# A change to a kernel

A Trainium2 kernel in raw Bass. Each change is traced through the code before it is run; then its result is given, and at the end why.

## The inputs

The reference program's inputs, by name, type and shape:

~~~text
x: float32 [8, 64, 256]
ctx_1024: float32 [8, 1024, 256]
mask_BxSxS2_ik1: int32 [8, 64, 1024]
L0_xattn_w_q: float32 [256, 256]
L0_xattn_w_k: float32 [256, 256]
L0_xattn_w_v: float32 [256, 256]
L0_xattn_w_o: float32 [256, 256]
L0_xattn_b_q: float32 [256]
L0_xattn_b_k: float32 [256]
L0_xattn_b_v: float32 [256]
L0_xattn_b_o: float32 [256]
L0_attn_log_dt: float32 [256, 1]
L0_attn_inv_w_real: float32 [256, 16]
L0_attn_w_imaginary: float32 [256, 16]
L0_attn_B: float32 [256, 16, 2]
L0_attn_P: float32 [1, 256, 16, 2]
L0_attn_C: float32 [256, 16, 2]
L0_attn_D: float32 [256]
L0_ffn_keys: float32 [16, 256]
L0_ffn_w1: float32 [16, 1024, 256]
L0_ffn_b1: float32 [16, 1024]
L0_ffn_w2: float32 [16, 256, 1024]
L0_ffn_b2: float32 [16, 256]
L0_ffn_rw: float32 [16, 256]
L0_ffn_rb: float32 [16]
L1_xattn_gamma: float32 [256]
L1_xattn_beta: float32 [256]
L1_attn_W_in: float32 [1024, 256]
L1_attn_W_out: float32 [256, 512]
L1_attn_W_sB: float32 [16, 512]
L1_attn_W_sC: float32 [16, 512]
L1_attn_W_sD1: float32 [128, 512]
L1_attn_W_sD2: float32 [512, 128]
L1_attn_conv_w: float32 [512, 1, 4]
L1_attn_conv_b: float32 [512]
L1_attn_A_param: float32 [512, 16]
L1_attn_D_param: float32 [512]
L1_ffn_gate_w: float32 [8, 256]
L1_ffn_wg: float32 [8, 128, 256]
L1_ffn_wu: float32 [8, 128, 256]
L1_ffn_wd: float32 [8, 256, 128]
L1_ffn_sg: float32 [128, 256]
L1_ffn_su: float32 [128, 256]
L1_ffn_sd: float32 [256, 128]
~~~

## The kernel

This version passes the check below. Parts that the changes do not touch are left out, as marked.

~~~python
from contextlib import ExitStack
import concourse.bass as bass
import numpy as np
from concourse import mybir
F32 = mybir.dt.float32
F32R = mybir.dt.float32r
I32 = mybir.dt.int32
ACT = mybir.ActivationFunctionType
ALU = mybir.AluOpType
AX = mybir.AxisListType
P = 128
B, S, D = 8, 64, 256
KEYS = 1024
TOK = B * S
# ... lines 15 to 19 left out
PAIRS, PAIR_W = HPC // 2, 2 * DH
EPS = 1e-5
NSTATE, MODES = 16, 5
E0, TOP0, F0 = 16, 4, 1024
FC = F0 // P
# ... lines 25 to 29 left out
EW = 2 * DC * F0
UNITS = FC
OVER = E0 - 1
TILES = E0 + OVER
WB, HB, YB = 5, 4, 4
# ... lines 35 to 39 left out
SPREAD_AT = tuple(UNITS * i + u for i, u in ((2, 4), (3, 0), (3, 4)))
X_PIECES = (HOT, HOT + 4, 16, TILES)
GS = 2
# ... lines 43 to 46 left out
SPLIT1_AT = {GROUPS * m + g: 3 * (m - 1) + i for m in (1, 2) for i, g in enumerate((1, 4, 6))}
# ... lines 48 to 50 left out
WINDOW = P + P // 2
KEY_TURN = ((0, 1, 1), (1, 0, 0), (1, 0, 1), (1, 1, 0))
UNITS1 = CC * GROUPS
HELD_BANKS, Y_BANK, GATE_BANK = (0, 2), 2, 3
# ... lines 55 to 62 left out
UP_BANKS, LAST_UP_BANKS, DOWN_BANKS, TURN_BANK = (0, 1, 7, 3), (0, 1, 7), (4, 5), 6
# ... lines 64 to 66 left out
FRONT = (TC - 1) * P
STACKS = D // 64
STAGE_AT, PHASE_AT, PLAN_END = 51 * 1024, 83 * 1024, 207 * 1024
def columns(widths):
    at, out = 0, {}
    for name, width in widths:
        out[name] = (at, at + width)
        at += width
    return out, at
# ... lines 76 to 106 left out
def build(nc, d, out):
    ctx = ExitStack()
    with ctx:
# ... lines 110 to 115 left out
        place = {"common": base, "stage": base + STAGE_AT, "phase": base + PHASE_AT}
        ends = {"common": place["stage"], "stage": place["phase"], "phase": base + PLAN_END}
        def sb(region, name, shape, dt=F32):
            width = int(np.prod(shape[1:])) * 4
            at = place[region]
            place[region] = at + -(-width // 64) * 64
            assert place[region] <= ends[region], (name, region, place[region] - ends[region])
            return nc.alloc_sbuf_tensor_at(name, shape, dt, offset=at)
# ... lines 124 to 128 left out
        X = sb("common", "X", [P, TC, D])
# ... lines 130 to 143 left out
        raw_at = [place["stage"], place["stage"] + EW * 4]
        staged = [sb("stage", f"raw{k + 1}", [P, EW]) for k in range(2)]
        place["stage"] = base + STAGE_AT
# ... lines 147 to 150 left out
        top = place["phase"]
        ctx_raw = sb("phase", "ctx_raw", [P, DC, KEYS])
        w_kv = [[sb("phase", f"w_{n}_{part_of}", [P, DC, width], F32R) for part_of in ("hi", "lo")]
                for n, width in (("k", DC * WINDOW), ("v", D))]
        k_part = [sb("phase", f"k_{n}", [P, DC, KEYS], F32R) for n in ("hi", "lo")]
        V = [sb("phase", f"V{k}", [P, KC, D]) for k in range(2)]
        probs = [sb("phase", f"probs{k}", [P, KEYS]) for k in range(2)]
        probsT = [sb("phase", f"probsT{k}", [P, KC, PAIRS, P]) for k in range(DC)]
        w_k = [of[:].rearrange("p i (c n) -> p i c n", c=DC) for of in w_kv[0]]
        heads = sb("phase", "heads", [P, 2])
        bq = sb("phase", "bq", [P, DC])
        bk = sb("phase", "bk", [P, 2, DC])
        q_part = [sb("phase", f"q_{n}", [P, DC, TOK], F32R) for n in ("hi", "lo")]
        q_heads = [sb("phase", f"q_heads_{n}", [P, 2, DC, 2, S], F32R) for n in ("hi", "lo")]
        negmax_raw = [sb("phase", f"negmax_raw{k}", [P, 1]) for k in range(2)]
        negmax = [sb("phase", f"negmax{k}", [P, 1]) for k in range(2)]
        sums = [sb("phase", f"sums{k}", [P, PAIRS]) for k in range(DC)]
        inv_sums = [sb("phase", f"inv_sums{k}", [P, PAIRS]) for k in range(DC)]
        inv_diag = sb("phase", "inv_diag", [P, PAIRS, P])
        own = sb("phase", "own", [P, 2, S])
        attn = sb("phase", "attn", [P, DC, P])
        s4 = {n: sb("phase", "s4_" + n, [P, DC * NSTATE]) for n in ("wr", "wi", "ew")}
        s4v = sb("phase", "s4_v", [P, 7, DC * NSTATE])
        s4t = sb("phase", "s4_t", [P, DC * NSTATE])
        s4g = [sb("phase", f"s4_g{k}", [P, MODES, DC * NSTATE]) for k in range(6)]
        s4p = sb("phase", "s4_p", [P, 8, MODES * DC, NSTATE])
        s4s = sb("phase", "s4_s", [P, 14, MODES, DC])
        s4dt = sb("phase", "s4_dt", [P, DC])
        s4l = [sb("phase", f"s4_l{k}", [P, B, DC, MODES]) for k in range(2)]
        place["phase"] = top
        tap_diag = sb("phase", "tap_diag", [P, DC, B, P])
        raw_at += [place["phase"] + EW * 4 * k for k in range(3)]
        raw_at = raw_at[-1:] + raw_at[:-1]
        raw = staged + [sb("phase", f"raw{k % WB}", [P, EW]) for k in range(3, WB + 1)]
        raw = raw[-1:] + raw[:-1]
        mid_at = place["phase"]
        mid_hi = [sb("phase", f"mid_hi{k}", [P, P], F32R) for k in range(HB)]
        mid_lo = [sb("phase", f"mid_lo{k}", [P, P], F32R) for k in range(HB)]
        mid = [nc.alloc_sbuf_tensor_at(f"mid{k}", [P, P], F32, offset=mid_at + k * P * 4) for k in range(HB)]
        xT = [sb("phase", f"xT{k}", [P, DC, P]) for k in range(2)]
        y_tile = [sb("phase", f"y_tile{k}", [P, D]) for k in range(YB)]
        logits = sb("phase", "logits", [P, TC, E0])
        sumsq = sb("phase", "sumsq", [P, TC])
        largest = sb("phase", "largest", [P, TC, 8])
        above = sb("phase", "above", [P, TC, E0])
        tied = sb("phase", "tied", [P, TC, E0])
        more = sb("phase", "more", [P, TC])
        rb = sb("phase", "rb", [P, E0])
        best = sb("phase", "best", [P, TC])
        gate = sb("phase", "gate", [P, TC, E0])
        gateT = sb("phase", "gateT", [E0, TC, P])
        nth = sb("phase", "nth", [P, TC, E0])
        past = sb("phase", "past", [P, E0, TOP0 - 1])
        extra = sb("phase", "extra", [P, E0])
        extra_sum = sb("phase", "extra_sum", [P, E0])
        shift = sb("phase", "shift", [P, E0])
        shifted = sb("phase", "shifted", [P, TC, E0])
        slot = sb("phase", "slot", [P, TC, E0])
        slot_f = sb("phase", "slot_f", [P, TC, TOP0])
        ended = sb("phase", "ended", [1, OVER, E0])
        owner_f = sb("phase", "owner_f", [1, OVER])
        assert place["phase"] <= top + 72 * 1024, place["phase"] - top
# ... lines 213 to 223 stand in the diff
        share = sb("phase", "share", [P, LAST, TC])
        spreadT = [sb("phase", f"spreadT{k}", [P, TC, P]) for k in range(LAST)]
        place["phase"] = aliased + (X_PIECES[2] - HOT) * D * 4
        spread = [sb("phase", f"spread{k}", [P, TC, P]) for k in range(LAST)]
        place["phase"] = aliased
        y_rows = sb("phase", "y_rows", [P, TC * TOP0, D])
        place["phase"] = aliased
        squares = sb("phase", "squares", [P, TC, D])
        place["phase"] = aliased + 8 * 1024
        conv_act = sb("phase", "conv_act", [P, DC, TOK])
        place["common"], common_end = base, place["common"]
        zero = sb("common", "zero", [P, TILES * D // 8])
        inc = sb("common", "inc", [P, P])
        picked = sb("common", "picked", [P, E0, TC + 2])
        afresh = sb("common", "afresh", [P, E0, TC + 2])
        sel = sb("common", "sel", [P, TC, E0])
        passed = sb("common", "passed", [P, E0, TC + 2])
        pos = sb("common", "pos", [P, TC, E0])
        by_tile = sb("common", "by_tile", [P, E0])
        first_row = sb("common", "first_row", [P, E0])
        over_row = sb("common", "over_row", [P, E0])
        restart = sb("common", "restart", [P, TC, E0])
        earlier = sb("common", "earlier", [P, P + 1])
        slots = sb("common", "slots", [P, TC * TOP0], I32)
        owner = sb("common", "owner", [1, OVER], I32)
        gate_top = sb("common", "gate_top", [P, TC, TOP0])
        assert place["common"] <= base + FIRST_W * 4
        place["common"] = common_end
        bc_rows = nc.dram_tensor("bc_rows", (2, NSTATE, TOK), F32, kind="Internal").ap()
        x_slots = nc.dram_tensor("x_slots", (TILES * P, D), F32, kind="Internal").ap()
        y_slots = nc.dram_tensor("y_slots", (TILES * P, D), F32, kind="Internal").ap()
        place["phase"] = top
        place["stage"] = base + STAGE_AT
        mask = [sb("phase", f"mask{k}", [P, KEYS], I32) for k in range(2)]
        ctxT2, ctxN2 = [], []
        for p in range(TC):
            ctxT2.append(sb("phase" if p else "stage", f"ctxT2{p}", [P, 2, DC, KEYS]))
            if p == TC - 1:
                mask_at = place["phase"]
                mask += [sb("phase", f"mask{q}", [P, KEYS], I32) for q in range(2, TC)]
                assert mask_at >= aliased + (X_PIECES[2] - HOT) * D * 4 and place["phase"] <= aliased + (TILES - WB + 2 - HOT) * D * 4
            ctxN2.append(sb("phase" if p else "stage", f"ctxN2{p}", [P, 2, KC, D]))
        probs2 = [sb("phase", f"probs2{k}", [P, KEYS]) for k in range(2)]
        probsT2 = [sb("phase", "probsT20", [P, KC, P])]
        mask_add = [nc.alloc_sbuf_tensor_at(f"mask_add{p}", [P, KEYS], F32R, offset=(mask_at + (p - 2) * KEYS * 4 if p >= 2 else top + p * KEYS * 4))
                    for p in range(TC)]
        place["phase"] = top
        probsT2.append(sb("phase", "probsT21", [P, KC, P]))
        place["phase"] = top
        place["stage"] = base + STAGE_AT
        BCbc = sb("phase", "BCbc", [P, 2, NSTATE, TOK])
        Bbc, Cbc = BCbc[:, 0], BCbc[:, 1]
        aT = sb("phase", "aT", [P, CC, TOK])
        gT = sb("phase", "gT", [P, CC, TOK])
        delta = sb("phase", "delta", [P, CC, TOK])
        drive = sb("phase", "drive", [P, CC, TOK])
        gated_sum = sb("phase", "gated_sum", [P, TOK])
        units = {"conv": place["phase"]}
        a_pad = sb("phase", "a_pad", [P, CC, B, S + KER - 1])
        a_last = [a_pad[:].rearrange("p c b s -> p (c b s)")[:, k * TOK:(k + 1) * TOK] for k in range(KER - 1)]
        conv_acc = sb("phase", "conv_acc", [P, CC, TOK])
        units["end"] = place["phase"]
# ... lines 286 to 290 left out
        units["stage"], units["first"], units["late"] = place["stage"], base, top
        assert place["stage"] + 3 * FW * 4 <= ends["stage"] and units["end"] + 3 * FW * 4 <= ends["phase"]
# ... lines 293 to 298 left out
        wf = [nc.alloc_sbuf_tensor_at(f"wf{n}", [P, FW], F32, offset=raw_at1[n]) for n in range(E1)]
        f_lo = [nc.alloc_sbuf_tensor_at(f"f_lo{n}", [P, FW], F32R, offset=raw_at1[n]) for n in range(E1)]
        f_hi = [nc.alloc_sbuf_tensor_at(f"f_hi{n}", [P, FW], F32R, offset=hi_at1[n]) for n in range(E1)]
        place["phase"] = top + NSTATE * TOK * 4
        x1_hi = sb("phase", "x1_hi", [P, DC, TOK], F32R)
        x1_lo = sb("phase", "x1_lo", [P, DC, TOK], F32R)
        act_f = [sb("phase", f"act_f{k}", [P, TOK]) for k in range(FB)]
        hid_f = [sb("phase", f"hid_f{k}", [P, TOK]) for k in range(FB)]
        hid_hi = [sb("phase", f"hid_hi{k}", [P, TOK], F32R) for k in range(FB)]
        hid_lo = [sb("phase", f"hid_lo{k}", [P, TOK], F32R) for k in range(FB)]
        assert place["phase"] <= top + 2 * NSTATE * TOK * 4
        place["phase"] = unit("late", 5)
        logits1 = sb("phase", "logits1", [P, TC, ROUTED1])
        above1 = sb("phase", "above1", [P, TC, ROUTED1, ROUTED1])
        tied1 = sb("phase", "tied1", [P, TC, ROUTED1, ROUTED1])
        rank1 = sb("phase", "rank1", [P, TC, ROUTED1])
        best1 = sb("phase", "best1", [P, TC])
        gate1 = sb("phase", "gate1", [P, TC, E1])
        banks = ctx.enter_context(nc.psum_tensor("banks", [P, 8, 512], F32))
        def pb(i):
            return banks[:, i, :] if isinstance(i, int) else banks[:, bass.ds(i, 1), :].rearrange("p a n -> p (a n)")
# ... lines 320 to 323 left out
        raw_loaded = [sem(f"raw_loaded{k}") for k in range(WB)]
# ... lines 325 to 349 left out
        rows_turned, xT_ready, y_taken = (sem(n) for n in ("rows_turned", "xT_ready", "y_taken"))
        rows_loaded = [sem(f"rows_loaded{k}") for k in range(len(X_PIECES) - 1)]
        y_stored = [sem(f"y_stored{k}") for k in range(YB)]
# ... lines 353 to 356 left out
        mid_hi_ready, mid_lo_ready, mid_before = q_hi_ready, q_lo_ready, DC - PLAIN * UNITS
        w2_hi_ready, w2_lo_ready, w2_hi_before, w2_lo_before = w_hi_ready, w_lo_ready, 2 - 2 * PLAIN, 3 - 2 * PLAIN
        share_ready, spread_ready, spread_turned, spreadT_ready = inverted, diag_ready, spread_taken, masked_ready
        share_before = DC * B
        last_taken, last_before = q_done, DC
        up_done, gelu_done, down_done = sem("up_done"), sem("gelu_done"), sem("down_done")
        mask_loaded = sem("mask_loaded")
        ctxT2_loaded, ctxN2_loaded = raw_loaded[1:], rows_loaded + [zeroed]
        maskneg_ready, scores2_done, max2_ready, exp2_done = (
            sem(n) for n in ("maskneg_ready", "scores2_done", "max2_ready", "exp2_done"))
        turned2, left2_ready, right2_ready, mixed_done = (sem(n) for n in ("turned2", "left2_ready", "right2_ready", "mixed_done"))
        mixed_taken = sem("mixed_taken")
        early_turned, early_ready = sem("early_turned"), sem("early_ready")
        expa_ready, pads_ready, ag_done, a_ready, g_ready = (sem(n) for n in ("expa_ready", "pads_ready", "ag_done", "a_ready", "g_ready"))
        conv1_ready, a_silu, bc_done, bc_ready = (sem(n) for n in ("conv1_ready", "a_silu", "bc_done", "bc_ready"))
        low_done, low_ready, step_done, abs_ready, soft_ready, drive_ready = (
            sem(n) for n in ("low_done", "low_ready", "step_done", "abs_ready", "soft_ready", "drive_ready"))
        soft_taken, relu_ready, cut_ready = (sem(n) for n in ("soft_taken", "relu_ready", "cut_ready"))
        rows_landed = [sem(f"rows_landed{g}") for g in range(GROUPS)]
        bc_stored, bc_stored_before = raw_loaded[1], 16 * len(range(1, TILES, WB)) + 16
        decay_ready, inject_ready, scanned, shown_ready, shown_used, y_ready, gated_ready = (
            sem(n) for n in ("decay_ready", "inject_ready", "scanned", "shown_ready", "shown_used", "y_ready", "gated_ready"))
        gates_done = sem("gates_done")
        conv3_ready, conv3_before = gate_turned, 1
        c_landed = raw_loaded[2:2 + SPLIT_ROWS]
        first_tap, exp_soft, projected = (sem(n) for n in ("first_tap", "exp_soft", "projected"))
        out1_done = sem("out1_done")
        logits1_done, centred1, gate1_exp, gate1_ready = (sem(n) for n in ("logits1_done", "centred1", "gate1_exp", "gate1_ready"))
        f_hi_ready, f_lo_ready, x1_hi_ready, x1_lo_ready, gu_done, first_rows, silu1_ready, hid_ready = (
            sem(n) for n in ("f_hi_ready", "f_lo_ready", "x1_hi_ready", "x1_lo_ready", "gu_done", "first_rows", "silu1_ready", "hid_ready"))
        skip_made = first_rows
        hid_hi_ready, hid_lo_ready, down1_done, combined1 = (
            sem(n) for n in ("hid_hi_ready", "hid_lo_ready", "down1_done", "combined1"))
        def a_held(h, m):
            at = (m % 2) * TOK // 2 if h == 0 else 0
            return pb(A_BANKS[h][m])[:, at:at + TOK // 2]
        def silus(h, m):
            return SILU_ORDER.index((h, m)) + 1
        def lagged(y, a, k):
            y, a = (of.rearrange("p (b s) -> p b s", b=HALF_B) for of in (y, a))
            return y[:, :, KER - 1 - k:], a[:, :, 0:S - (KER - 1 - k)]
        def starts(m):
            return delta[:, m, :].rearrange("p (b s) -> p b s", b=B)[:, :, 0:1]
        def plain(i):
            return i < PLAIN or i >= COLD
# ... lines 402 to 407 stand in the diff
            return 16 * len(range(k, COLD, YB))
        def norm_of(k, t):
            return TC * (k - 1) + t + 1
        def value_at(b, v, last=False):
            return 8 * b + (len(FIRST_BANKS) + ((1, 3, 4, 5)[v] if last else 1 + 2 * v))
        def key_at(b, j):
            return 8 * b + (len(FIRST_BANKS) + 2 + 2 * j)
        def heads_at(pair, half):
            row = PAIR_W * ((pair + 2 * half) % PAIRS)
            return slice(row, row + PAIR_W)
        wf_loaded = [(s, 16) for s in loaded.values()] + [(ctx_loaded, 16 * B), (mask_loaded, 16 * TC), (raw_loaded[0], raw_loads(0))]
        assert len(wf_loaded) == E1
        def down_bank1(n):
            return {E1 - 3: 0, E1 - 2: 2}.get(n, 6)
        block = ctx.enter_context(nc.Block())
        @block.sync
        def _(sp):
            sp.dma_start(X[:], d["x"].rearrange("(c p) n -> p c n", p=P)).then_inc(loaded["x"], 16)
            sp.dma_start(table[:], d["table"]).then_inc(loaded["table"], 16)
            sp.dma_start(first[:], d["first"]).then_inc(loaded["first"], 16)
            sp.dma_start(ctx_raw[:], d["ctxT"][0]).then_inc(ctx_loaded, 16)
            sp.dma_start(rows[:], d["rows"]).then_inc(loaded["rows"], 16)
            sp.dma_start(later[:], d["later"]).then_inc(loaded["later"], 16)
            sp.dma_start(b2[:], d["b2"]).then_inc(loaded["b2"], 16)
            with sp.Fori(0, B - 1) as n:
                sp.wait_ge(ctx_lo_ready, DC * n + DC)
                sp.dma_start(ctx_raw[:], d["ctxT"][bass.ds(n + 1, 1)].rearrange("a p c n -> p (a c) n")).then_inc(ctx_loaded, 16)
            def expert(i):
                if i < E0:
                    of = d["w0"][i]
                else:
                    if i == E0:
                        sp.wait_ge(slots_ready, 2)
                    e = sp.value_load(owner[0:1, i - E0:i - E0 + 1], min_val=0, max_val=E0 - 1)
                    of = d["w0"][bass.ds(e, 1)].rearrange("a p n -> p (a n)")
                sp.dma_start(raw[i % WB][:], of).then_inc(raw_loaded[i % WB], 16)
            def context_T(p):
                sp.dma_start(ctxT2[p][:], d["ctxT"][2 * p:2 * p + 2].rearrange("b p c n -> p b c n"))\
                    .then_inc(ctxT2_loaded[p], 16)
            def context_N(p):
                sp.dma_start(ctxN2[p][:], d["ctxN"][2 * p:2 * p + 2].rearrange("b p k n -> p b k n"))\
                    .then_inc(ctxN2_loaded[p], 16)
            for k, pieces in enumerate((value_at(B - 2, 3), 8 * B)):
# ... lines 451 to 465 left out
            sp.wait_ge(down_done, UNITS)
            expert(WB)
# ... lines 468 to 473 left out
            for i in range(TILES):
                sp.wait_ge(down_done, UNITS * (i + 1))
                if i and i + WB < TILES:
                    expert(i + WB)
# ... lines 478 to 480 left out
                if i == TILES - WB:
                    masks(range(2, TC))
                if i >= TILES - WB:
                    p, normal = divmod(i - (TILES - WB), 2)
                    (context_N if normal else context_T)(p)
            for k in range(YB):
# ... lines 487 to 500 left out
            for g in range(1, 1 + SPLIT_ROWS):
                for k, landed in enumerate((rows_landed[g], c_landed[g - 1])):
# ... lines 503 to 508 left out
            for h in range(2):
                sp.wait_ge(x_updated, LAYERS + h)
                sp.dma_start(out.rearrange("(c p) n -> p c n", p=P)[:, 2 * h:2 * h + 2, :], X[:, 2 * h:2 * h + 2, :]).then_inc(stored, 16)
            sp.wait_ge(stored, 32)
        @block.gpsimd
        def _(pool):
# ... lines 515 to 519 left out
            def split_heads(b, c):
# ... lines 521 to 524 left out
                for q, to in zip(q_part, q_heads):
                    for turned, at, out_at in ((0, slice(0, P), slice(0, P)), (1, slice(half, P), slice(0, half)), (1, slice(0, half), slice(half, P))):
                        last = nc.gpsimd.tensor_tensor(
                            to[out_at, turned, c], over(q[at, c, bass.ds(b * S, S)], 2, 1).bitcast(F32),
                            over(heads[at, :], S, 2), ALU.mult)
# ... lines 530 to 667 left out
                nc.gpsimd.tensor_tensor(taps[:, 0, :], taps[:, 0, :], part(later, LATER, "D"), add).then_inc(taps_ready, 1)
# ... lines 669 to 676 left out
            for n, (a, b) in enumerate(((0, P), (P, WINDOW))):
# ... lines 678 to 723 left out
            for t in range(TC):
                for j in range(TOP0):
                    k = TOP0 * t + j
                    nc.gpsimd.indirect_dma_start(x_slots, bass.IndirectOffsetOnAxis(slots[:, k:k + 1], 0), xn[:, t, :], None)\
                        .then_inc(scattered, 16)
            def down_low(i):
                for h in range(2):
                    pool.wait_ge(w2_hi_ready, w2_hi_before + 2 * i + h + 1)
                    cols = slice(h * EW // 4, (h + 1) * EW // 4)
                    nc.gpsimd.tensor_tensor(w2_lo[i % WB][:, cols], raw[i % WB][:, EW // 2:][:, cols], w2_hi[i % 2][:, cols].bitcast(F32),
# ... lines 734 to 742 left out
            def store_tile(i):
                pool.wait_ge(y_taken, i + 1)
                pool.dma_start(y_slots[i * P:(i + 1) * P, :], y_tile[i % YB][:]).then_inc(y_stored[i % YB], 16)
            def gather_rows(t):
                for j in range(TOP0):
                    k = TOP0 * t + j
                    nc.gpsimd.indirect_dma_start(y_rows[:, k, :], None, y_slots, bass.IndirectOffsetOnAxis(slots[:, k:k + 1], 0))\
# ... lines 750 to 756 left out
            for k in range(YB):
# ... lines 758 to 771 left out
            for h, cols in enumerate(HALVES):
# ... lines 773 to 817 left out
        def _(act):
# ... lines 819 to 869 left out
            for n, (a, b) in enumerate(((0, P), (P, WINDOW))):
# ... lines 871 to 880 left out
            for k, bank in enumerate(FIRST_BANKS):
# ... lines 882 to 915 left out
            def down_high(i, h):
                if h == 0:
                    act.wait_ge(raw_loaded[i % WB], 16 * (i // WB + 1))
                    if i >= PLAIN + 2:
                        act.wait_ge(down_done, UNITS * (i - 1))
                cols = slice(h * EW // 4, (h + 1) * EW // 4)
                nc.scalar.activation(w2_hi[i % 2][:, cols], raw[i % WB][:, EW // 2:][:, cols], ACT.Copy).then_inc(w2_hi_ready, 1)
# ... lines 923 to 928 left out
            def take_last(i):
                act.wait_ge(down_done, UNITS * (i + 1))
                act.wait_ge(y_stored[i % YB], 16 * (i // YB))
                nc.scalar.activation(y_tile[i % YB][:], pb(DOWN_BANKS[i % 2])[:, 0:D], ACT.Copy).then_inc(last_taken, 1)
            for i in range(TILES):
                if i < E0:
                    at = UNITS * i
                else:
                    if i == E0:
                        act.wait_ge(slots_ready, 2)
                    at = act.value_load(owner[0:1, i - E0:i - E0 + 1], min_val=0, max_val=E0 - 1) * UNITS
                for u in range(UNITS):
                    n = UNITS * i + u
                    act.wait_ge(up_done, n + 1)
                    held = up_bank(n)[:, 0:P]
                    to = held
                    if plain(i):
# ... lines 946 to 948 left out
                    nc.scalar.activation(to, held, ACT.Gelu, bias=b1[:, bass.ds(at + u, 1)]).then_inc(gelu_done, 1)
# ... lines 950 to 953 left out
                    if i == COLD and u == UNITS // 2:
# ... lines 955 to 1036 left out
            def decays(m, g):
# ... lines 1038 to 1044 left out
                for s in range(GS):
                    at = NSTATE * m + GS * g + s
                    last = nc.scalar.activation(two(HELD_BANKS[g % 2])[:, s * TOK:(s + 1) * TOK], delta[:, m, :], ACT.Copy,
                                                scale=exp_a[:, at:at + 1])
# ... lines 1049 to 1102 left out
            for h, tok in enumerate(HALVES):
# ... lines 1104 to 1110 left out
        def _(dve):
            order = Order(dve, dve_step)
            def norm_stats(k, t):
                nc.vector.bn_stats(stats[:, t, :], X[:, t, :]).then_inc(stats_ready, 1)
# ... lines 1115 to 1120 left out
            def norm_tile(k, t):
                dve.wait_ge(rstd_ready, norm_of(k, t))
                nc.vector.tensor_scalar(xn[:, t, :], X[:, t, :], moments[:, t, 0:1], rstd[:, t:t + 1],
                                        ALU.subtract, ALU.mult).then_inc(xn_ready, 1)
            def layer_norm(k):
                for i in range(TC + 3):
                    for stage, do in enumerate((norm_stats, norm_moments, norm_variance, norm_tile)):
# ... lines 1128 to 1151 left out
            for g, (rows_of, others) in enumerate(((lower, upper), (upper, lower))):
# ... lines 1153 to 1182 left out
            def gather(b, par, c):
# ... lines 1184 to 1191 left out
                nc.vector.tensor_reduce(attn[:, c, par * S:(par + 1) * S], own[:].rearrange("p h s -> p s h"),
                                        AX.X, ALU.add).then_inc(attn_ready, 1)
            def add_tile(n):
                dve.wait_ge(out_done, n + 1)
                dve.wait_ge(tile_added, n + 1)
                to = X[:, n, :] if isinstance(n, int) else X[:, bass.ds(n, 1), :].rearrange("p t n -> p (t n)")
                nc.vector.tensor_tensor(to, to, pb(7)[:, 256:512], ALU.add).then_inc(tile_added, 1)
            def largest1(b, i):
                dve.wait_ge(scores_done, 8 * b + (i + 1))
                nc.vector.tensor_reduce(negmax_raw[i % 2][:], two(i % 2), AX.X, ALU.max, negate=True).then_inc(raw_max, 1)
# ... lines 1202 to 1236 left out
            for k, bank in enumerate(FIRST_BANKS):
# ... lines 1238 to 1240 left out
            nc.vector.tensor_tensor(X[:], X[:], over(part(rows, ROWS, "bo"), TC, 1), ALU.add).then_inc(tile_added, 1)
# ... lines 1242 to 1273 left out
            def add_back(k):
                dve.wait_ge(back_done, k + 1)
                a, b = ((0, 2), (2, 3), (3, 4))[k]
                order.step(nc.vector.tensor_tensor(X[:, a:b, :], X[:, a:b, :], pb(BACK_BANKS[k])[:, 0:(b - a) * D].rearrange("p (t n) -> p t n", n=D),
# ... lines 1278 to 1290 left out
            def top(values, n, before, count, greater, equal, place_of):
# ... lines 1292 to 1302 left out
                order.step(nc.vector.tensor_reduce(place_of, greater, AX.X, ALU.add))
# ... lines 1304 to 1306 left out
            def router():
# ... lines 1308 to 1319 left out
                order.mark(nc.vector.tensor_reduce(more[:], above[:], AX.X, ALU.add))
# ... lines 1321 to 1337 left out
            def place_rows():
# ... lines 1339 to 1345 left out
                order.step(nc.vector.tensor_reduce(extra[:], past[:], AX.X, ALU.add))
# ... lines 1347 to 1352 left out
                order.step(nc.vector.tensor_reduce(slot_f[:], gate_of[:], AX.X, ALU.add))
                nc.vector.tensor_copy(slots[:], slot_f[:].rearrange("p t j -> p (t j)")).then_inc(slots_ready, 1)
            def owners():
                order.step(nc.vector.tensor_tensor(ended[:], over(extra_sum[0:1, :], OVER, 1), over(inc[0:1, 0:OVER], E0, 2), ALU.is_lt))
                order.step(nc.vector.tensor_reduce(owner_f[:], ended[:], AX.X, ALU.add))
                nc.vector.tensor_scalar(owner[:], owner_f[:], float(E0 - 1), None, ALU.min).then_inc(slots_ready, 1)
            def gates():
                dve.wait_ge(gate_exp, 1)
                order.step(nc.vector.tensor_tensor(gate[:], gate[:], sel[:], ALU.mult))
                order.step(nc.vector.tensor_reduce(best[:], gate[:], AX.X, ALU.add))
                order.step(nc.vector.reciprocal(best[:], best[:]))
                nc.vector.tensor_tensor(gate[:], gate[:], over(best[:], E0, 2), ALU.mult).then_inc(gate_ready, 1)
                dve.wait_ge(gate_ready, 1)
                order.step(nc.vector.tensor_tensor(gate_of[:], chosen[:], over(gate[:], TOP0, 2), ALU.mult))
                order.step(nc.vector.tensor_reduce(gate_top[:], gate_of[:], AX.X, ALU.add))
            def spread_gates():
                for k in range(LAST):
                    order.mark(nc.vector.tensor_scalar(rel[:, k], slot_f[:], 1.0 - P * (COLD + k), None, ALU.add))
                order.settle()
                order.step(nc.vector.tensor_scalar(inside[:], rel[:], 1.0, None, ALU.is_ge))
                order.step(nc.vector.scalar_tensor_tensor(inside[:], rel[:], float(P), inside[:], ALU.is_le, ALU.mult))
                order.step(nc.vector.tensor_tensor(rel[:], rel[:], inside[:], ALU.mult))
                order.mark(nc.vector.tensor_reduce(row_of[:], rel[:], AX.X, ALU.add))
                order.step(nc.vector.tensor_tensor(inside[:], inside[:], over(gate_top[:], LAST, 1), ALU.mult))
                nc.vector.tensor_reduce(share[:], inside[:], AX.X, ALU.add).then_inc(share_ready, 1)
                order.settle()
                dve.wait_ge(share_ready, share_before + 1)
                for k in range(LAST):
                    for t in range(TC):
                        last = nc.vector.tensor_scalar(spread[k][:, t, :], inc[:], row_of[:, k, t:t + 1], share[:, k, t:t + 1],
                                                       ALU.is_equal, ALU.mult)
                    last.then_inc(spread_ready, 1)
            def take_rows(i):
                dve.wait_ge(rows_turned, i + 1)
                if i >= 2:
                    dve.wait_ge(up_done, UNITS * (i - 1))
                nc.vector.tensor_copy(xT[i % 2][:].rearrange("p c n -> p (c n)"), pb(TURN_BANK)[:, 0:DC * P]).then_inc(xT_ready, 1)
            def take_mid(n):
                held = up_bank(n)[:, 0:P]
                dve.wait_ge(gelu_done, n + 1)
                dve.wait_ge(down_done, n - (HB - 1))
                nc.vector.tensor_copy(mid_hi[n % HB][:], held).then_inc(mid_hi_ready, 1)
                dve.wait_ge(mid_hi_ready, mid_before + n + 1)
                nc.vector.tensor_tensor(mid_lo[n % HB][:], held, mid_hi[n % HB][:].bitcast(F32), ALU.subtract).then_inc(mid_lo_ready, 1)
            def take_tile(i):
# ... lines 1398 to 1404 stand in the diff
            order.settle()
            place_rows()
            take_rows(0)
            for i in range(1, HOT):
                one_hot(i)
            owners()
            for i in range(PLAIN):
                take_rows(i + 1)
                if i == 0:
                    gates()
                    spread_gates()
                if i + 1 < PLAIN:
                    take_tile(i)
            for i in range(PLAIN, COLD):
                for u in range(UNITS):
                    take_mid(UNITS * i + u)
                    if u == 2:
                        take_tile(i - 1)
                    if u == 5 and i + 1 < TILES:
                        take_rows(i + 1)
            take_tile(COLD - 1)
            for i in range(COLD + 1, TILES):
                take_rows(i)
            def combine(t):
                dve.wait_ge(gathered[t], 16 * TOP0)
                for j in range(TOP0):
                    order.step(nc.vector.scalar_tensor_tensor(X[:, t, :], y_rows[:, TOP0 * t + j, :], gate_top[:, t, j:j + 1],
                                                              X[:, t, :], ALU.mult, ALU.add))
            def greatest(p):
                k = p % 2
                dve.wait_ge(scores2_done, p + 1)
                order.step(nc.vector.tensor_reduce(stat2[:, p, 0:1], two(k), AX.X, ALU.max))
                nc.vector.tensor_scalar(stat2[:, p, 0:1], stat2[:, p, 0:1], -1.0 / 16, None, ALU.mult).then_inc(max2_ready, 1)
            def normalise(p):
                dve.wait_ge(exp2_done, p + 1)
                order.step(nc.vector.tensor_scalar(stat2[:, p, 1:2], stat2[:, p, 1:2], stat2[:, p, 1:2], EPS, ALU.mult, ALU.mult))
                raw, scaled = pb(6 + p % 2)[:, 0:D], xn[:, p, :]
                dve.wait_ge(mixed_done, p + 1)
                order.step(nc.vector.bn_stats(stats[:, p, :], raw))
                order.step(nc.vector.bn_aggr(moments[:, p, :], stats[:, p, :]))
                nc.vector.tensor_tensor(stat2[:, p, 2:3], moments[:, p, 1:2], stat2[:, p, 1:2], ALU.add).then_inc(pair_var_ready, 1)
                nc.vector.scalar_tensor_tensor(scaled, raw, moments[:, p, 0:1], part(rows, ROWS, "gamma"),
# ... lines 1447 to 1449 left out
                order.mark(nc.vector.scalar_tensor_tensor(X[:, p, :], scaled, stat2[:, p, 3:4], X[:, p, :], ALU.mult, ALU.add))
            def add_sums(a, b):
                dve.wait_ge(bias_done, (b + 1) // 2)
                order.step(nc.vector.tensor_tensor(X[:, a:b, :], X[:, a:b, :],
                                                   banks[:, 2:4, :].rearrange("p a (t n) -> p (a t) n", n=D)[:, a:b, :], ALU.add))
            def arrive(t):
# ... lines 1456 to 1458 left out
                order.mark(nc.vector.tensor_tensor(X[:, t, :], X[:, t, :], part(rows, ROWS, "beta"), ALU.add))
# ... lines 1460 to 1530 left out
            for m in range(CC):
                for g in range(GROUPS):
                    n = GROUPS * m + g
                    held = two(HELD_BANKS[g % 2])
                    dve.wait_ge(decay_ready, n + 1)
                    dve.wait_ge(inject_ready, n + 1)
                    nc.vector.tensor_tensor_scan(held, held, inject[g % 2][:].rearrange("p g n -> p (g n)"),
# ... lines 1538 to 1547 left out
                    nc.vector.tensor_tensor(shown[g % 2][:].rearrange("p g n -> p (g n)"), held,
# ... lines 1549 to 1553 left out
            for h in range(2):
                dve.wait_ge(out1_done, h + 1)
                last = nc.vector.tensor_copy(X[:, 2 * h:2 * h + 2, :], pb(6 + h).rearrange("p (t n) -> p t n", t=2))
# ... lines 1557 to 1560 left out
            def centre_logits():
                dve.wait_ge(logits1_done, 1)
                raw_logits = pb(6)[:, 0:TC * ROUTED1].rearrange("p (t e) -> p t e", t=TC)
                order.step(nc.vector.tensor_reduce(best1[:], raw_logits, AX.X, ALU.max))
                nc.vector.tensor_tensor(logits1[:], raw_logits, over(best1[:], ROUTED1, 2), ALU.subtract).then_inc(centred1, 1)
                nc.vector.memset(gate1[:], 1.0).then_inc(gate1_ready, 1)
            def route():
                dve.wait_ge(gate1_exp, 1)
                order.step(nc.vector.tensor_reduce(best1[:], logits1[:], AX.X, ALU.add))
# ... lines 1570 to 1602 left out
            def add_gated(n, tiles):
                for t in tiles:
                    y = pb(down_bank1(n) + t // 2)[:, (t % 2) * D:(t % 2 + 1) * D]
                    last = nc.vector.scalar_tensor_tensor(X[:, t, :], y, gate1[:, t, n:n + 1], X[:, t, :], ALU.mult, ALU.add)
# ... lines 1607 to 1640 left out
        def _(pe):
            def mm(o, lhsT, rhs, start, stop):
                return nc.tensor.matmul(o, lhsT, rhs, start=start, stop=stop)
            def weights(tile, layout, name, parts):
                return part(tile, layout, name).rearrange("p (c n) -> p c n", c=parts)
            def keep_running(bank, times, columns=later[:, 0:512]):
                for _ in range(times):
                    mm(pb(bank), ident, columns, True, True)
# ... lines 1649 to 1665 left out
            for g in range(DC):
                for i in range(DC):
                    for k in range(2):
                        last = mm(pb(Q_BANKS[g])[64 * k:64 * k + 64, :], wq[:, i, 2 * g + k, 0, :], xnT[:, i, :], i == 0, i == DC - 1)
                last.then_inc(q_done, 1)
            def three(o, a, b):
                passes = [(a[x][i], b[y][i]) for i in range(DC) for x, y in ((0, 0), (0, 1), (1, 0))]
                for n, (x, y) in enumerate(passes):
                    last = mm(o, x, y, n == 0, n == len(passes) - 1)
                return last
            def project_keys(piece, b, par, c, half, bank=4):
# ... lines 1677 to 1679 left out
                at = half * (WINDOW - P)
                w = [[w_k[x][:, i, c, at:at + P] for i in range(DC)] for x in range(2)]
# ... lines 1682 to 1700 left out
            def weigh(b, par, c, q):
                pe.wait_ge(piece_taken, value_at(b, q, isinstance(b, int) and b == B - 1))
                if q == 0:
# ... lines 1704 to 1708 left out
                    for j in range(PAIRS):
                        mm(pb(7)[PAIR_W * j:PAIR_W * (j + 1), P:2 * P], part(table, TABLE, "pick"), inv_diag[:, j, :], True, True)
                for kc in (2 * q, 2 * q + 1):
                    for j in range(PAIRS):
                        at = c * P + PAIR_W * j
                        last = mm(pb(7)[PAIR_W * j:PAIR_W * (j + 1), 0:P], V[par][:, kc, at:at + PAIR_W],
                                  probsT[c][:, kc, j, :], kc == 0, kc == KC - 1)
                last.then_inc(quarter_done, 1)
            def project_out(n):
                pe.wait_ge(attn_ready, 4 * n + 4)
                wo = weights(later, LATER, "wo", DC)
                for c in range(DC):
                    last = mm(pb(7)[:, 256:512], attn[:, c, :], wo[:, c, :], c == 0, c == DC - 1)
                last.then_inc(out_done, 1)
            def scores(b, d):
# ... lines 1724 to 1731 left out
                for n, (x, y) in enumerate(((0, 0), (0, 1), (1, 0))):
                    for j in range(2):
                        for half in range(2):
                            at = heads_at(pair + j, half)
                            done = mm(pb(2 * j + half), q_heads[x][at, half, c], k_part[y][at, c, half * 512:(half + 1) * 512], n == 0, n == 2)
# ... lines 1737 to 1769 left out
            for k, bank in enumerate(FIRST_BANKS):
# ... lines 1771 to 1781 left out
            def conv_front(c):
                pe.wait_ge(diag_made, c + 3)
                for l in range(FRONT // S):
                    last = mm(pb(FRONT_BANKS[c])[:, l * S:FRONT], tap_diag[:, c, l, :], xnT[:, c, 0:FRONT - l * S], l == 0, l == FRONT // S - 1)
                last.then_inc(conv_ready, 1)
            def conv_into_rest(c, l, source, begin=False, end=False):
                a, b = max(source[0], FRONT - l * S), min(source[1], TOK - l * S)
                at = c * P - FRONT + l * S
                return mm(pb(REST_BANK)[:, a + at:b + at], tap_diag[:, c, l, :], xnT[:, c, a:b], begin, end)
# ... lines 1791 to 1793 left out
            def turn_back(tiles, bank):
                for n, t in enumerate(tiles):
# ... lines 1796 to 1822 left out
            def dispatch(i):
# ... lines 1824 to 1826 left out
                for c in range(DC):
                    for t in range(TC):
                        last = mm(pb(TURN_BANK)[:, c * P:(c + 1) * P], xn[:, t, c * P:(c + 1) * P], hot[i][:, t, :], t == 0, t == TC - 1)
                last.then_inc(rows_turned, 1)
            def turn_rows(i):
                if i < HOT:
                    return dispatch(i)
                if i in X_PIECES:
                    pe.wait_ge(rows_loaded[X_PIECES.index(i)], 16)
                if i:
                    pe.wait_ge(xT_ready, i)
                for c in range(DC):
                    last = nc.tensor.transpose(pb(TURN_BANK)[:, c * P:(c + 1) * P], x_rows[:, i - HOT, c * P:(c + 1) * P], ident)
                last.then_inc(rows_turned, 1)
            def up(n):
                i, u = divmod(n, UNITS)
                if u == 0:
                    pe.wait_ge(raw_loaded[i % WB], 16 * (i // WB + 1))
                    pe.wait_ge(xT_ready, i + 1)
                if n >= COLD * UNITS + len(LAST_UP_BANKS):
                    pe.wait_ge(gelu_done, n - len(LAST_UP_BANKS) + 1)
                for c in range(DC):
                    at = c * F0 + u * P
                    last = mm(up_bank(n)[:, 0:P], raw[i % WB][:, at:at + P], xT[i % 2][:, c, :], c == 0, c == DC - 1)
                last.then_inc(up_done, 1)
            def down(n):
                i, u = divmod(n, UNITS)
                if plain(i):
                    pe.wait_ge(gelu_done, n + 1)
                else:
                    if u % (UNITS // 2) == 0:
                        pe.wait_ge(w2_lo_ready, w2_lo_before + 2 * i + u // (UNITS // 2) + 1)
                    pe.wait_ge(mid_lo_ready, mid_before + n + 1)
                if u == 0 and i >= 2:
                    if i - 2 < COLD:
                        pe.wait_ge(y_taken, i - 1)
                    else:
                        pe.wait_ge(last_taken, last_before + i - 1 - COLD)
                o = pb(DOWN_BANKS[i % 2])[:, 0:D]
                if plain(i):
                    at = EW // 2 + u * D
                    passes = [(mid[n % HB][:], raw[i % WB][:, at:at + D])]
                else:
                    cols = slice(u * D, (u + 1) * D)
# ... lines 1871 to 1878 stand in the diff
                mm(pb(3)[:, 0:E0 * (TC + 1)], earlier[:, 0:P], picked[:, :, 1:TC + 2], True, False)
                pe.wait_ge(sel_ready, 2)
                mm(pb(3)[:, 0:E0 * (TC + 1)], ones, passed[:, :, 0:TC + 1], False, True).then_inc(counted, 1)
            def square_keys():
                pe.wait_ge(keys_ready, 2)
                for c in range(DC):
                    last = mm(pb(SQUARE_BANK)[:, 0:E0], ones, key_sq[:, c, :], c == 0, c == DC - 1)
                last.then_inc(logits_done, 1)
            def route(t):
                pe.wait_ge(early_ready, t + 1)
                for c in range(DC):
                    last = mm(pb(LOGIT_BANKS[t])[:, 0:E0], xnT[:, c, t * P:(t + 1) * P], key_sum[:, c, :], c == 0, c == DC - 1)
                last.then_inc(logits_done, 1)
            square_keys()
            turn_tokens(3, 0, ROUTE_BANKS)
            turn_tokens(3, 1, ROUTE_BANKS)
            for t in range(TC):
                route(t)
                if t + 2 < TC:
                    turn_tokens(3, t + 2, ROUTE_BANKS)
            def turn_spread(k):
                pe.wait_ge(spread_ready, share_before + k + 1)
                if k:
                    pe.wait_ge(spreadT_ready, share_before + k)
                for t in range(TC):
                    last = nc.tensor.transpose(pb(SUM_BANKS[0])[:, t * P:(t + 1) * P], spread[k][:, t, :], ident)
                last.then_inc(spread_turned, 1)
            def turn_gates():
                pe.wait_ge(spreadT_ready, share_before + LAST)
                pe.wait_ge(gate_ready, 1)
                for t in range(TC):
                    last = nc.tensor.transpose(pb(SUM_BANKS[0])[0:E0, t * P:(t + 1) * P], gate[:, t, :], ident)
                last.then_inc(gate_turned, 1)
            def sums_of(t):
                return pb(SUM_BANKS[t // 2])[:, (t % 2) * D:(t % 2 + 1) * D]
            def begin_sums():
                pe.wait_ge(gateT_ready, 1)
                pe.wait_ge(loaded["b2"], 16)
                for t in range(TC):
                    mm(sums_of(t), gateT[:, t, :], b2[:], t % 2 == 0, False)
            def add_last(k):
                pe.wait_ge(last_taken, last_before + k + 1)
                for t in range(TC):
                    done = mm(sums_of(t), spreadT[k][:, t, :], y_tile[(COLD + k) % YB][:], False, k == LAST - 1 and t % 2 == 1)
# ... lines 1923 to 1928 left out
            for n in range(TILES * UNITS):
                i, u = divmod(n, UNITS)
# ... lines 1931 to 1936 left out
                if i == COLD and u == UNITS - 1:
                    begin_sums()
                if i > COLD and u == UNITS - 2:
                    add_last(i - 1 - COLD)
                if n + AHEAD < TILES * UNITS:
# ... lines 1942 to 1945 left out
            def open_scores(p):
# ... lines 1947 to 1950 left out
                for half in range(2):
                    mm(pb(2 * k + half), ident_r[:], mask_add[p][:, half * 512:(half + 1) * 512], True, False)
            def score2(p):
# ... lines 1954 to 1956 left out
                for half in range(2):
                    for c in range(DC):
                        for b in range(2):
                            last = mm(pb(2 * k + half)[64 * b:64 * b + 64, :], xnT[:, c, p * P + S * b:p * P + S * (b + 1)],
# ... lines 1961 to 1971 left out
            def mix2(p):
# ... lines 1973 to 1977 left out
                for kc in range(KC):
                    for b in range(2):
                        last = mm(pb(6 + p % 2)[64 * b:64 * b + 64, 0:D], probsT2[p % 2][:, kc, S * b:S * (b + 1)], ctxN2[p][:, b, kc, :],
# ... lines 1981 to 2000 left out
            def project_in(o, m, cols=slice(0, TOK)):
                for c in range(DC):
                    last = mm(o, w_in[:, c, m * P:(m + 1) * P], xnT[:, c, cols], c == 0, c == DC - 1)
# ... lines 2004 to 2017 left out
            def project_low(m):
                pe.wait_ge(a_silu, max(silus(0, m), silus(1, m)))
                return mm(pb(LOW_BANK), w_sd1[:, m, :], aT[:, m, :], m == 0, m == CC - 1)
            def project_bc(m):
                return mm(pb(BC_BANK)[0:2 * NSTATE, :], w_sbc[:, m, :], aT[:, m, :], m == 0, m == CC - 1)
            w_sd2 = part(later, LATER, "w_sd2")
            def project_step(m):
                mm(pb(STEP_BANKS[m]), w_sd2[:, m * P:(m + 1) * P], lowT[:], True, True).then_inc(step_done, 1)
            def spread_row(k, s):
# ... lines 2027 to 2029 left out
                mm(pb(6 + s), over(ident[0:2 * NSTATE, j], P, 1), bc[:], True, True).then_inc(step_done, 1)
# ... lines 2031 to 2055 left out
            def sum_states(m, g):
# ... lines 2057 to 2062 left out
                if g == SKIP_AT:
                    pe.wait_ge(skip_made, 2 * GS + m + 1)
                    mm(pb(Y_BANK), skip_diag[:, m * P:(m + 1) * P], aT[:, m, :], False, False)
                for s in range(GS):
                    last = mm(pb(Y_BANK), ident, shown[g % 2][:, s, :], g == 0 and s == 0, g == GROUPS - 1 and s == GS - 1)
# ... lines 2068 to 2072 left out
            def project_out1(m, last):
                pe.wait_ge(gated_ready, m + 1)
                for t in range(TC):
                    done = mm(pb(6 + t // 2)[:, (t % 2) * D:(t % 2 + 1) * D], gated_sum[:, t * P:(t + 1) * P],
# ... lines 2077 to 2082 left out
            for t in range(TC):
                last = mm(pb(6 + t // 2)[:, (t % 2) * D:(t % 2 + 1) * D], ident, X[:, t, :], t % 2 == 0, False)
# ... lines 2085 to 2107 left out
            def down_tiles(n, tiles):
                k = n % FB
                for t in tiles:
                    tok = slice(t * P, (t + 1) * P)
                    hi, lo, w_hi_, w_lo_ = hid_hi[k][:, tok], hid_lo[k][:, tok], f_hi[n][:, 2 * D:3 * D], f_lo[n][:, 2 * D:3 * D]
                    for i, (h, w) in enumerate(((hi, w_hi_), (hi, w_lo_), (lo, w_hi_))):
                        last = mm(pb(down_bank1(n) + t // 2)[:, (t % 2) * D:(t % 2 + 1) * D], h, w, i == 0, i == 2)
# ... lines 2115 to 2127 left out
            for t in range(TC):
                for c in range(DC):
                    last = mm(pb(6)[:, t * ROUTED1:(t + 1) * ROUTED1], xnT[:, c, t * P:(t + 1) * P], gate_w[:, c, :],
# ... lines 2131 to 2226 left out
~~~

## The check

Each version is built for the chip and then run in the instruction-level simulator with its race detector on. The run must end, and the outputs must be finite and agree with the reference within bounds. A version can fail by a data race, a semaphore race, a deadlock, NaN or inf, wrong values, a read of memory that it has not written, or a refusal by the build. The simulator fills memory that was never written with NaN and refuses most reads of bytes that still belong to an earlier tile.

## Change 1, to the kernel above

~~~diff
--- before.py
+++ after.py
@@ -213,11 +213,15 @@
         place["phase"] = top + 72 * 1024
         aliased = place["phase"]
         x_rows = sb("phase", "x_rows", [P, TILES - HOT, D])
-        w2_hi = [sb("phase", f"w2_hi{k}", [P, EW // 2], F32R) for k in range(2)]
+        hi_at = [place["phase"] + k * EW * 2 for k in range(2)]
+        place["phase"] += EW * 4
         hot = [nc.alloc_sbuf_tensor_at(f"hot{i}", [P, TC, P], F32, offset=place["phase"] - (i + 1) * TC * P * 4) for i in range(HOT)]
         chosen = sb("phase", "chosen", [P, TC, TOP0, E0])
         gate_of = sb("phase", "gate_of", [P, TC, TOP0, E0])
-        w2_lo = [nc.alloc_sbuf_tensor_at(f"w2_lo{k}", [P, EW // 2], F32R, offset=at + EW * 2) for k, at in enumerate(raw_at)]
+        lo_at = [at + EW * 2 for at in raw_at]
+        w2_from, w2_words = min(lo_at), (max(hi_at) + EW * 2 - min(lo_at)) // 4
+        w2_parts = nc.alloc_sbuf_tensor_at("w2_parts", [P, w2_words], F32R, offset=w2_from)
+        w2_hi, w2_lo = ([w2_parts[:, (at - w2_from) // 4:(at - w2_from) // 4 + EW // 2] for at in ats] for ats in (hi_at, lo_at))
         rel = sb("phase", "rel", [P, LAST, TC, TOP0])
         inside = sb("phase", "inside", [P, LAST, TC, TOP0])
         row_of = sb("phase", "row_of", [P, LAST, TC])
@@ -402,6 +406,12 @@
         def up_bank(n):
             late = n - COLD * UNITS
             return pb(UP_BANKS[n % len(UP_BANKS)] if late < 0 else LAST_UP_BANKS[late % len(LAST_UP_BANKS)])
+        def parts_apart(i):
+            return (hi_at[i % 2] - lo_at[i % WB]) // 4
+        def joined(i):
+            return not plain(i) and parts_apart(i) < 2 ** 15
+        def both_parts(i, u):
+            return bass.AP(tensor=w2_parts, offset=(lo_at[i % WB] - w2_from) // 4 + u * D, ap=[[w2_words, P], [parts_apart(i), 2], [1, D]])
         def raw_loads(k):
             return 16 * len(range(k, TILES, WB))
         def y_stores(k):
@@ -1398,7 +1408,12 @@
                 dve.wait_ge(down_done, UNITS * (i + 1))
                 if i >= YB:
                     dve.wait_ge(y_stored[i % YB], 16 * (i // YB))
-                nc.vector.tensor_copy(y_tile[i % YB][:], pb(DOWN_BANKS[i % 2])[:, 0:D]).then_inc(y_taken, 1)
+                held = pb(DOWN_BANKS[i % 2])
+                if joined(i):
+                    taken = nc.vector.tensor_reduce(y_tile[i % YB][:], held.rearrange("p (k n) -> p n k", k=2), AX.X, ALU.add)
+                else:
+                    taken = nc.vector.tensor_copy(y_tile[i % YB][:], held[:, 0:D])
+                taken.then_inc(y_taken, 1)
             router()
             count_within()
             centre()
@@ -1871,8 +1886,11 @@
                     w_hi, w_lo = w2_hi[i % 2][:, cols], w2_lo[i % WB][:, cols]
                     h_hi, h_lo = mid_hi[n % HB][:], mid_lo[n % HB][:]
                     passes = [(h_hi, w_hi), (h_hi, w_lo), (h_lo, w_hi)]
+                    if joined(i):
+                        mm(pb(DOWN_BANKS[i % 2]).rearrange("p (k n) -> p k n", k=2), h_hi, both_parts(i, u), u == 0, False)
+                        passes = [(h_lo, w_hi)]
                 for k, (h, w) in enumerate(passes):
-                    last = mm(o, h, w, u == 0 and k == 0, u == UNITS - 1 and k == len(passes) - 1)
+                    last = mm(o, h, w, u == 0 and k == 0 and not joined(i), u == UNITS - 1 and k == len(passes) - 1)
                 last.then_inc(down_done, 1)
             def count_rows():
                 pe.wait_ge(sel_ready, 1)
~~~

### Trace

1. Hunks in order.
- Layout: `w2_hi` stops being two tensors. `hi_at` holds their addresses, and `w2_hi` and `w2_lo` become slices of one F32R tensor `w2_parts` that spans `min(lo_at)` to the end of `w2_hi[1]`.
- Helpers: `parts_apart`, `joined` and `both_parts` (a hand-built three-dim operand).
- DVE `take_tile`: reads 512 columns of bank 4 or 5 and folds two halves with `tensor_reduce` for joined tiles; the increment of `y_taken` moves to `taken`.
- PE `down`: for joined tiles one 512-column matmul replaces the passes (h_hi, w_hi) and (h_hi, w_lo), and (h_lo, w_hi) stays on `o`. `last` loses its start flag there.

2. Space. EW = 2·2·1024 = 4096 words (DC = 256/128 = 2). Each old `w2_hi` took 2048·4 = 8192 bytes, a multiple of 64. The new `place["phase"] += EW * 4` advances 16384, the same total. `hi_at` steps by EW·2 = 8192. `hot` and everything below therefore keep their addresses, and the `chosen` call still asserts the bound.

3. Does each slice name the old bytes? A `w2_lo[k]` slice starts at word (raw_at[k] + 8192 − w2_from)/4 and runs 2048 words, which is the second half of raw[k]. `raw_at` is rotated by one in the same way as `raw`: the order [ph2, stage0, stage1, ph0, ph1] matches raw0, raw1, raw2, raw3, raw4. `w2_hi[k]` starts at (hi_at[k] − w2_from)/4. `w2_words` ends at hi_at[1] + 8192, so the last slice ends exactly at the row's end. Writers keep their names: ACT `down_high` writes `w2_hi[i % 2][:, cols]`, and Pool writes `w2_lo[i % WB][:, cols]` with h·1024 to (h+1)·1024. An AP takes the same column slice and `.bitcast(F32)` that a handle did.

4. Does the large tensor disturb its neighbours? It lies over raw, x_rows and others, but allocation writes nothing. The kernel already places names over each other (`w2_lo` over raw, `mid` over `mid_hi`, `hot` over `w2_hi`). Only the named slices are accessed.

5. Is `both_parts` legal? Dim 0 is `[w2_words, P]`, exactly one row, as the Trainium skill's SBUF page demands for partitions. The second step must fit a signed-size 16-bit field; that page reports 32768 elements failing. `joined` requires `parts_apart(i) < 2 ** 15`, so 32767 is the largest step. `hi_at` lies beyond base+155 KiB and every lo address below it, so the step is positive. A staged slot begins at base+59 KiB for lo; its distance to hi may exceed 128 KiB, and such tiles simply fall back. HOT is on an omitted line, but either outcome has a coherent branch. The stepping stays within the partition: offset + parts_apart lands at hi_at[i%2] + u·256 words. For u = 7 the run is words 1792 to 2047 of each part, inside both slices.

6. Matmul shape. Output `[P,2,256]` is 512 fp32 = 2048 bytes, one bank; the moving operand is `[P,2,256]` = 512, at the limit. F32R with 512 columns already occurs in `scores`. A moving operand with two free dims also occurs, in `picked[:, :, 1:TC+2]`.

7. Are the weights written before the read? The joint matmul stands after `w2_lo_ready` for half u//4 and after `mid_lo_ready`. Pool's `down_low` first waits for `w2_hi_ready` of that half, so lo ready implies hi ready. `mid_lo` follows a wait on `mid_hi_ready` in `take_mid`. Units 0, 3, 4 and 7 use halves 0, 0, 1, 1; `u % 4 == 0` makes the waits at 0 and 4. Every byte is ordered.

8. Accumulation, first trip u = 0 in tile i. The joint matmul has start True: bits of the whole bank on all quadrants are cleared, then 512 columns are overwritten: columns 0–255 = h_hi·w_lo, columns 256–511 = h_hi·w_hi. Next (h_lo, w_hi) has start `u == 0 and k == 0 and not joined(i)` = False, so it adds in 0–255. Middle trip u = 4: the joint has start False, so both halves add. Last u = 7: stop on the second matmul. The fold gives hi·lo + lo·hi + hi·hi, the three old products. A second start inside the group would have wiped the sums; the `not joined(i)` term prevents that.

9. Could the upper half stay "open", because only columns 0–255 see stop? The PSUM page says `last_mm` has no observable effect. The printed code also has such a case: in `add_last` stop is given only for odd t, and `add_sums` reads the even-t columns too.

10. Does anything else live in columns 256–511 of banks 4 and 5 now? UP_BANKS are 0, 1, 7, 3, the turn bank is 6, `add_sums` reads banks 2 and 3. Old groups with start already cleared bits of the whole bank. Some lines between the loop's calls (1931 to 1936) are omitted and are not guessed at.

11. Bank reuse. Tile i at u = 0 waits `y_taken >= i - 1`, that is tile i−2 in the same bank taken. `y_taken` now comes from the reduce itself, so both halves have been read before overwriting. `take_tile(i)` waits `down_done >= 8(i+1)`, incremented by the last matmul of unit 7; the TensorE page says matmuls complete in program order, so the joint is done as well. No PE write and DVE read of one bank overlap.

12. Freeing of operands. Raw slot reload waits `down_done` 8(i+1); `w2_hi` overwrite waits 8(i−1); `mid_hi` waits n−(HB−1). The joint matmul precedes `last` of its unit in each case, so these counts still cover it. Counts are unchanged, one increment per unit.

13. Consumers. `take_tile` runs for tiles below COLD only; plain ones are not joined and copy 0–255. ACT's `take_last` takes tiles from COLD on, all plain, hence not joined. Writer and reader use the same `joined(i)`.

14. The reduce. `held` is [P,512]; "p (k n) -> p n k" yields [P,256,2] and AX.X leaves [P,256] into fp32 `y_tile`. One PSUM input, SBUF output: legal for VectorE. The same form appears with `own` and "p h s -> p s h". Rounding differs only in summation order.

15. Weighing. No fault was followed to a failure. The riskiest access is `both_parts`, a long-stride read across many live tensors; its touched words are just the two 256-word runs, ordered by the `w2_lo_ready` wait, and the step is bounded by `parts_apart(i) < 2 ** 15`. What remains is how the builder and the race detector treat so wide a hand-built pattern. Forecast: the check should pass.

Verdict before the run: it passes the check (chance of passing: 80 in 100).

### Result

The version passed the check. It also gave the right result on a Trainium2 chip.

## Why change 1 passed

A near version read memory that it had not written, or went out of bounds:

~~~text
RuntimeError: Attempt to read data for sbuf tensor w2_parts_176 (id: 133) accessed memory that's potentially conflicting with
  - w2_hi0_163 (line 123, 
~~~

From that version to this one:

~~~diff
--- before.py
+++ after.py
@@ -215,12 +215,12 @@
         x_rows = sb("phase", "x_rows", [P, TILES - HOT, D])
         hi_at = [place["phase"] + k * EW * 2 for k in range(2)]
-        w2_hi = [sb("phase", f"w2_hi{k}", [P, EW // 2], F32R) for k in range(2)]
+        place["phase"] += EW * 4
         hot = [nc.alloc_sbuf_tensor_at(f"hot{i}", [P, TC, P], F32, offset=place["phase"] - (i + 1) * TC * P * 4) for i in range(HOT)]
         chosen = sb("phase", "chosen", [P, TC, TOP0, E0])
         gate_of = sb("phase", "gate_of", [P, TC, TOP0, E0])
         lo_at = [at + EW * 2 for at in raw_at]
-        w2_lo = [nc.alloc_sbuf_tensor_at(f"w2_lo{k}", [P, EW // 2], F32R, offset=at) for k, at in enumerate(lo_at)]
         w2_from, w2_words = min(lo_at), (max(hi_at) + EW * 2 - min(lo_at)) // 4
         w2_parts = nc.alloc_sbuf_tensor_at("w2_parts", [P, w2_words], F32R, offset=w2_from)
+        w2_hi, w2_lo = ([w2_parts[:, (at - w2_from) // 4:(at - w2_from) // 4 + EW // 2] for at in ats] for ats in (hi_at, lo_at))
         rel = sb("phase", "rel", [P, LAST, TC, TOP0])
         inside = sb("phase", "inside", [P, LAST, TC, TOP0])
~~~

The riskiest access is the new read in `both_parts`: one operand on `w2_parts` takes a 256-word run from the low part and one from the high part. The simulator refuses most reads of bytes that still belong to another tensor, a rule of the check, and the message shows this read refused. So the bytes must have been written as `w2_parts`.

The line `w2_hi, w2_lo = ([w2_parts[:, ...` ensures that: the slices that ACT's `down_high` and Pool's `down_low` write are now views of the same tensor that the matmul reads. Each view starts at the old address, and `place["phase"] += EW * 4` reserves the 16384 bytes the two old tensors took.

The near version already had `w2_parts`, but kept `sb("phase", f"w2_hi{k}", ...)` and the separate `w2_lo` tensors. Its message names a read of `w2_parts` conflicting with `w2_hi0`: right addresses, other owner. The message breaks off there; `w2_lo` owners are likely listed too.

The pattern itself stays in the partition: dim 0 steps one row, `[w2_words, P]`, and `parts_apart(i) < 2 ** 15` keeps the next step within the 16-bit field of the Trainium skill's SBUF page. The near version's arithmetic addresses the same bytes, so its refusal belongs to the checker; what a chip would do with it is not shown.

The trace in hindsight. The forecast was right. Step 3 came nearest to the deciding point, but its "Writers keep their names" is true of the Python names only: the tensor written changes from `w2_hi0`, `w2_hi1` and the `w2_lo` tensors to `w2_parts`. That change is what makes the read legal. Step 4 noted overlaid names without asking which tensor owns the bytes at the read.

Recounted and right: 8192 bytes per part, words 1792 to 2047 for u = 7, the 512-column output of 2048 bytes, the waits at u = 0 and 4.

Step 9 leans on the unprinted `SUM_BANKS`, step 10 on lines left out, step 13 on the unprinted calls of `take_last`. The result settles step 15's doubt: the builder and race detector accept the wide pattern, and the chip gave right values.

To carry over. When a change reads several buffers through one new tensor laid over them, check that the last write of those bytes before the read also goes through that tensor, since matching addresses alone do not satisfy the simulator. Check too that the hand-built pattern's later step fits the 16-bit field and its runs stay inside the intended parts.
